# A change to a kernel

A Trainium2 kernel in raw Bass. Each change is traced through the code before it is run; then its result is given, and at the end why.

## The inputs

From the reference program:

~~~python
kernel_name = 'mk_xattn_ffn_d1_seqx_r4_1ec210'
~~~

The reference program's inputs, by name, type and shape:

~~~text
x: float32 [4, 512, 512]
ctx_512: float32 [4, 1601, 128]
L0_xattn_Wq: float32 [2048, 512]
L0_xattn_w_kc_q: float32 [16, 128, 384]
L0_xattn_w_kc_kv: float32 [16, 128, 128]
L0_xattn_W_qr: float32 [16, 384, 64]
L0_xattn_W_kr: float32 [16, 128, 64]
L0_xattn_Wo: float32 [512, 2048]
L0_ffn_router_w: float32 [512, 8]
L0_ffn_router_b: float32 [8]
L0_ffn_expert_w: float32 [8, 512, 512]
L0_ffn_expert_b: float32 [8, 512]
L0_ffn_proj_w: float32 [512, 512]
L0_ffn_proj_b: float32 [512]
L0_ffn_norm_w: float32 [512]
~~~

## The kernel

This version passes the check below. Parts that the changes do not touch are left out, as marked.

~~~python
from contextlib import ExitStack
import numpy as np
import concourse.bass as bass
from concourse import mybir
F32 = mybir.dt.float32
F32R = mybir.dt.float32r
U32 = mybir.dt.uint32
ACT = mybir.ActivationFunctionType
ALU = mybir.AluOpType
AX = mybir.AxisListType
P = 128
B, S, D = 4, 512, 512
L, C = 1601, 128
H, K, CQ, R = 16, 128, 384, 64
E = 8
LT = (L + P - 1) // P
LR = L - (LT - 1) * P
ST = S // P
KD = D // P
QT = CQ // P
CH = 402
CHUNKS = [(c * CH, min(CH, L + 1 - c * CH), min(CH, L - c * CH)) for c in range(4)]
GROUPS = [range(4 * g, min(4 * g + 4, LT)) for g in range(4)]
HW = S // 2
NT = B * ST
LN_EPS, RMS_EPS = 1e-5, 1e-6
WQ = D + CQ
OUT_STAGE = (2, 2, 3, 3)
AK = 2
EARLY = {"ew": [P, E * KD, D], "eb": [P, E, D], "pb": [P, D], "nw": [P, D], "x_norm": [P, D],
         "rw_in": [P, KD, E], "rb": [P, E], "lane": [P, E]}
class Place:
    def __init__(self, h, n, p, fold, stored=None, next_batch=None):
        self.h, self.n, self.p, self.fold, self.stored, self.next_batch = h, n, p, fold, stored, next_batch
    def has(self, d):
        return self.h is None or 0 <= self.h + d < H
def heads_of(eng, b, step, first=True, last=True):
    n0 = b * H
    for h in (0, 1):
        step(Place(h, n0 + h, h % 2, first, stored=None if first else b))
    with eng.Fori(1, H // 2 - 1) as i:
        for p in (0, 1):
            step(Place(None, n0 + i * 2 + p, p, first))
    for h in range(H - 2, H + 1):
        step(Place(h, n0 + h, h % 2, first, next_batch=None if last else b + 1))
def batches(eng, step):
    step(0, True, False)
    with eng.Fori(1, B - 1) as b:
        step(b, False, False)
    step(B - 1, False, True)
def build(nc, x, kv, w_first, w_fold, w_score, router_w, router_b, expert_w, expert_b, proj_w,
          proj_b, norm_w, rope_q, rope_k, iota, out):
    with ExitStack() as ctx:
        sem = lambda name: ctx.enter_context(nc.semaphore(name))
        x1_dram = nc.dram_tensor("x1_scratch", (P, NT, D), F32).ap()
        fold_g = nc.dram_tensor("g_scratch", (H, P, CQ), F32).ap()
        fold_o = nc.dram_tensor("wo_scratch", (H, P, D), F32).ap()
        x1_stored = sem("x1_stored")
        with ExitStack() as mem:
            early = {name: mem.enter_context(nc.sbuf_tensor("early_" + name, shape, F32))
                     for name, shape in EARLY.items()}
        everyone = lambda v: v.rearrange("(a n) -> a n", a=1).broadcast_to([P, v.shape[0]])
# ... lines 63 to 81 stand in the diff
        kv_in = shared.enter_context(nc.sbuf_tensor("kv_in", [P, LT, C], F32))
    xnT = pair("xnT", [P, KD, S])
    wq = pair("wq", [P, D])
    wr = pair("wr", [P, 2 * CQ])
    qk = pair("qk", [P, S])
    qr = pair("qr", [P, QT, S])
    x_next = sb("x_next", [P, ST, D])
    trig_k = sb("trig_k", [P, 2, LT, C // 2])
    cos_q = sb("cos_q", [P, QT, S])
    sin_q = sb("sin_q", [P, QT, S])
    straight = sb("straight", [P, QT, S])
    turned_q = sb("turned_q", [P, QT, S])
    with ExitStack() as shared:
        fold_in = shared.enter_context(nc.sbuf_tensor("fold_in", [P, C + D], F32))
        score_in = shared.enter_context(nc.sbuf_tensor("score_in", [R, CQ + C], F32))
    xn = [sb(f"xn{p}", [P, D]) for p in (0, 1)]
    sb("fold_rest", [P, C + D + CQ + C - 2 * D])
    wq_in = sb("wq_in", [P, D])
    wr_in = sb("wr_in", [P, 2 * CQ])
    kvT = pair("kvT", [P, LT * P])
    kvl = pair("kvl", [P, LT, C])
    wo = pair("wo", [P, D])
    qc = [pair(f"qc{p}", [P, S]) for p in (0, 1)]
    ctxT = pair("ctxT", [P, S])
    e32 = [sb(f"e32_{p}", [P, L + 1]) for p in (0, 1)]
    x1 = sb("x1", [P, ST, D])
    wo_in = sb("wo_in", [P, D])
    ident = sb("ident", [P, P])
# ... lines 110 to 116 stand in the diff
    var = sb("var", [P, ST])
    std = sb("std", [P, ST])
    rstd = sb("rstd", [P, ST])
# ... lines 120 to 122 left out
    eT = [pair(f"eT{f}", [P, LT, HW]) for f in (0, 1)]
    psum = lambda name, shape: mem.enter_context(nc.psum_tensor(name, shape, F32))
# ... lines 125 to 128 left out
    tables_in, kv_loaded, x_in = sem("tables_in"), sem("kv_loaded"), sem("x_in")
    rotary_in = sem("rotary_in")
    score_loaded, fold_loaded = sem("score_loaded"), sem("fold_loaded")
    made_g, made_o, copied_g, copied_o = sem("made_g"), sem("made_o"), sem("copied_g"), sem("copied_o")
    g_stored, o_stored = sem("g_stored"), sem("o_stored")
    wq_loaded, wr_loaded, wo_loaded = sem("wq_loaded"), sem("wr_loaded"), sem("wo_loaded")
    ident_zero, ident_ready, pad_ready = sem("ident_zero"), sem("ident_ready"), sem("pad_ready")
    stat_made, var_ready, eps_added, std_ready, rstd_ready, xn_ready = (sem("stat_made"), sem("var_ready"),
        sem("eps_added"), sem("std_ready"), sem("rstd_ready"), sem("xn_ready"))
    kv_mult, kv_roped, kv_hi, kv_lo = sem("kv_mult"), sem("kv_roped"), sem("kv_hi"), sem("kv_lo")
    pro_turned, pro_hi, pro_lo = sem("pro_turned"), sem("pro_hi"), sem("pro_lo")
# ... lines 140 to 146 stand in the diff
    qb_ready, rope_mult, rope_sum = sem("qb_ready"), sem("rope_mult"), sem("rope_sum")
    rope_hi, rope_lo = sem("rope_hi"), sem("rope_lo")
    qc_ready, qc_hi, qc_lo = sem("qc_ready"), sem("qc_hi"), sem("qc_lo")
    op_ready, op_done = sem("op_ready"), sem("op_done")
    f32 = lambda ap: ap.bitcast(F32)
    with nc.Block() as block:
        @block.sync
        def _(sp):
            one = lambda t, h: t[bass.ds(h, 1)].rearrange("a p n -> (a p) n")
            def load_inputs(b, first):
                if not first:
                    sp.wait_ge(op_done, b * 64 - 60)
                sp.dma_start(x_next[:], x[bass.ds(b, 1)].rearrange("a (t p) d -> p (a t) d", p=P)).then_inc(x_in, 16)
# ... lines 160 to 162 left out
                kv_b = kv[bass.ds(b, 1)]
                sp.dma_start(kv_in[:, 0:LT - 1, :], kv_b[:, 0:(LT - 1) * P].rearrange("a (t p) c -> p (a t) c", p=P)).then_inc(kv_loaded, 16)
                sp.dma_start(kv_in[0:LR, LT - 1, :], kv_b[:, (LT - 1) * P:L].rearrange("a p c -> (a p) c")).then_inc(kv_loaded, 16)
            def load_weights(b, first, last):
                if first:
                    return load_and_fold()
                def load_query(h, free):
                    sp.wait_ge(wq_lo, free)
                    sp.dma_start(wq_in[:], one(w_first, h)[:, 0:D]).then_inc(wq_loaded, 16)
                def load_rotary(h, free):
                    sp.wait_ge(wr_lo, free)
                    sp.dma_start(wr_in[:, 0:CQ], one(w_first, h)[:, D:WQ]).then_inc(wr_loaded, 16)
                    sp.dma_start(wr_in[:, CQ:2 * CQ], one(fold_g, h)).then_inc(wr_loaded, 16)
                def load_out(h, free):
                    sp.wait_ge(wo_lo, free)
                    sp.dma_start(wo_in[:], one(fold_o, h)).then_inc(wo_loaded, 16)
# ... lines 179 to 199 left out
            def load_and_fold():
# ... lines 201 to 209 left out
                def load_fold(h):
                    sp.wait_ge(made_o, h)
                    sp.dma_start(fold_in[:], one(w_fold, h)).then_inc(fold_loaded, 16)
                def store_g(h):
                    sp.wait_ge(copied_g, h + 1)
                    sp.dma_start(one(fold_g, h), wr_in[:, CQ:2 * CQ]).then_inc(g_stored, 16)
                def store_o(h):
                    sp.wait_ge(copied_o, h + 1)
                    sp.dma_start(one(fold_o, h), wo_in[:]).then_inc(o_stored, 16)
                def place(n, has):
# ... lines 220 to 228 left out
                sp.dma_start(wq_in[:], one(w_first, 0)[:, 0:D]).then_inc(wq_loaded, 16)
                sp.dma_start(wr_in[:, 0:CQ], one(w_first, 0)[:, D:WQ]).then_inc(wr_loaded, 16)
                sp.wait_ge(pro_turned, 4)
                sp.dma_start(score_in[:], one(w_score, 0)).then_inc(score_loaded, 16)
                sp.dma_start(fold_in[:], one(w_fold, 0)).then_inc(fold_loaded, 16)
# ... lines 234 to 241 left out
                place(0, at(0))
                with sp.Fori(1, H - 3) as n:
                    place(n, lambda d: True)
                for h in range(H - 3, H):
                    place(h, at(h))
                load_inputs(1, False)
                store_o(H - 1)
            load_inputs(0, True)
            sp.dma_start(cos_q[:], rope_q[0]).then_inc(tables_in, 16)
# ... lines 251 to 258 stand in the diff
            pool.wait_ge(ident_zero, 1)
            nc.gpsimd.affine_select(out=ident[:], in_=ident[:], compare_op=ALU.not_equal, fill=1.0, base=0,
                                    pattern=[[-1, P]], channel_multiplier=1).then_inc(ident_ready, 1)
            def low(out, full, high):
                return nc.gpsimd.tensor_tensor(out, full, f32(high), ALU.subtract)
            def first_low(n):
                pool.wait_ge(wq_hi, n + 1)
                low(wq[1][:], wq_in[:], wq[0][:]).then_inc(wq_lo, 1)
            def rotary_low(n):
                pool.wait_ge(wr_hi, n + 1)
                low(wr[1][:], wr_in[:], wr[0][:]).then_inc(wr_lo, 1)
            def rope(n, m):
                pool.wait_ge(rope_mult, n * 3 + max(2, m + 1))
                nc.gpsimd.tensor_tensor(straight[:, m, :], straight[:, m, :], turned_q[:, m, :], ALU.add).then_inc(rope_sum, 1)
            def rope_low(n, m):
                pool.wait_ge(rope_hi, n * 3 + (m + 1))
                low(qr[1][:, m, :], straight[:, m, :], qr[0][:, m, :]).then_inc(rope_lo, 1)
            def head(at):
# ... lines 277 to 279 left out
                if at.has(-1):
                    pool.wait_ge(wo_hi, n)
                    low(wo[1][:], wo_in[:], wo[0][:]).then_inc(wo_lo, 1)
# ... lines 283 to 301 left out
        def _(pe):
            def split_product(out, w, xx, first, last):
                nc.tensor.matmul(out, w[0], xx[0], start=first, stop=False)
                nc.tensor.matmul(out, w[0], xx[1], start=False, stop=False)
                return nc.tensor.matmul(out, w[1], xx[0], start=False, stop=last)
            def chain_a(n, part):
                if part[0] == 0:
                    pe.wait_ge(wq_lo, n + 1)
                for k in part:
                    w = [t[:, k * P:(k + 1) * P] for t in wq]
                    mm = split_product(item_bank[:], w, [t[:, k, :] for t in xnT], k == 0, k == KD - 1)
                if part[-1] == KD - 1:
                    mm.then_inc(qa_ready, 1)
            def chain_b(n, m):
                if m == 0:
                    pe.wait_ge(wr_lo, n + 1)
                    pe.wait_ge(qa_lo, n + 1)
                else:
# ... lines 320 to 322 left out
            def chain_c(n):
                pe.wait_ge(rope_mult, n * 3 + 3)
                for m in range(QT):
# ... lines 326 to 328 left out
                    mm = split_product(item_bank[:], w, [t[:, m, :] for t in qr], m == 0, m == QT - 1)
                mm.then_inc(qc_ready, 1)
            def scores(at, t, c):
# ... lines 332 to 334 left out
                if t > 0 or at.h != 0:
                    pe.wait_ge(exp_done, at.n * 16 + (4 * t + c - 3))
                q = [w[:, t * P:(t + 1) * P] for w in qc[at.p]]
                split_product(score_bank[:, c, 0:width], q, [k[:, lo:lo + width] for k in kvT], True, True).then_inc(scores_ready, 1)
            def turn(n, h, t, g, added=None):
                if g < 3:
                    last_key = min((GROUPS[g][-1] + 1) * P, L)
                    pe.wait_ge(exp_done, n * 16 + (4 * t + -(-last_key // CH)))
# ... lines 343 to 346 left out
                for i, lt in enumerate(GROUPS[g]):
                    rows = min(P, L - lt * P)
                    mm = nc.tensor.transpose(turn_bank[g % 2][0:rows, i, :], e32[t % 2][:, lt * P:lt * P + rows], ident[:])
                mm.then_inc(e_turned, 1)
            def fold_score(n, bank):
                pe.wait_ge(score_loaded, n * 16 + 16)
                for m in range(QT):
                    mm = nc.tensor.matmul(bank[:, m * P:(m + 1) * P], score_in[:, m * P:(m + 1) * P],
                                          score_in[:, CQ:CQ + C], start=True, stop=True)
                mm.then_inc(made_g, 1)
# ... lines 357 to 361 left out
            def context(n, half, part, first=False):
# ... lines 363 to 368 left out
                for lt in range(LT):
                    rows = min(P, L - lt * P)
                    mm = nc.tensor.matmul(out, kvl[kp][0:rows, lt, :], eT[half][ep][0:rows, lt, :],
                                          start=(part == 0 and lt == 0), stop=(part == 2 and lt == LT - 1))
                if part == 2:
                    mm.then_inc(pv_done, 1)
# ... lines 375 to 388 left out
            def outputs_before(n, t, bank, any_before):
                before, heads = (t - 1, 1) if t > 0 else (ST - 1, 2)
                those = [j for j in range(ST) if OUT_STAGE[j] == before and j % 2 == bank]
                return n * 4 + (those[-1] + 1 - heads * 4) if those and any_before else None
            def head(at):
                n = at.n
                for t in range(ST):
                    for c in range(4):
# ... lines 397 to 404 left out
                        if t == 0 and at.has(-1):
                            turn(n - 1, None, ST - 1, c, outputs_before(n, 0, c, at.has(-2)))
                    if t == 0:
                        if at.has(-1):
                            context(n - 1, 0, 2)
                            if at.fold:
                                fold_output(n - 1)
                        if at.has(1):
                            chain_a(n + 1, range(0, KD))
                    if t == 1:
                        if at.has(1):
                            chain_b(n + 1, 0)
                        if at.has(2) and at.fold:
                            pe.wait_ge(e_lo, n * 16 + 3)
# ... lines 419 to 442 left out
            def turn_inputs(b, first, g):
# ... lines 444 to 447 left out
                if g < 4:
                    pe.wait_ge(xn_ready, b * 4 + (g + 1))
                    for k in range(KD):
                        mm = nc.tensor.transpose(turn_bank[g % 2][:, k, :], xn[g % 2][:, k * P:(k + 1) * P], ident[:])
                else:
                    if g == 4:
                        pe.wait_ge(kv_roped, b * 2 + 2)
                    for i, lt in enumerate(GROUPS[g - 4]):
                        mm = nc.tensor.transpose(turn_bank[g % 2][:, i, :], kv_r[:, lt, :], ident[:])
                mm.then_inc(pro_turned, 1)
            def batch(b, first, last):
                n0 = b * H
                for g in range(4):
                    turn_inputs(b, first, g)
                pe.wait_ge(pro_lo, b * 8 + 4)
                chain_a(n0, range(KD))
                if first:
                    fold_score(0, ctx_bank)
                turn_inputs(b, first, 4)
                for m in range(QT):
                    chain_b(n0, m)
# ... lines 469 to 478 left out
        def _(act):
            def hi(out, in_):
                return nc.scalar.activation(out, in_, ACT.Copy)
            def chain_hi(n, m):
                act.wait_ge(rope_sum, n * 3 + (m + 1))
                hi(qr[0][:, m, :], straight[:, m, :]).then_inc(rope_hi, 1)
            def turn_hi(n, h, t, g):
# ... lines 486 to 490 left out
                hi(eT[half][0][0:rows, 4 * g:4 * g + k, (t % 2) * P:(t % 2 + 1) * P], turn_bank[g % 2][0:rows, 0:k, :]).then_inc(e_hi, 1)
            def query_weights_hi(n, first=False):
                act.wait_ge(wq_loaded, n * 16 + 16)
                if not first:
                    act.wait_ge(qa_ready, n)
                hi(wq[0][:], wq_in[:]).then_inc(wq_hi, 1)
            def rotary_weights_hi(n, fold, first=False):
# ... lines 498 to 504 left out
                hi(wr[0][:], wr_in[:]).then_inc(wr_hi, 1)
# ... lines 506 to 563 left out
            def batch(b, first, last):
# ... lines 565 to 574 left out
                act.wait_ge(qa_ready, n0 + 1)
                hi(qk[0][:], item_bank[:]).then_inc(qa_hi, 1)
# ... lines 577 to 586 left out
                hi(kvl[0][:], kv_r[:]).then_inc(kv_hi, 1)
                act.wait_ge(qc_ready, n0 + 1)
                hi(qc[0][0][:], item_bank[:]).then_inc(qc_hi, 1)
# ... lines 590 to 594 left out
            act.dma_start(x1_dram[:, B * ST - ST:B * ST, :], x1[:]).then_inc(x1_stored, 16)
        @block.vector
        def _(dve):
            def low(out, full, high):
                return nc.vector.tensor_tensor(out, full, f32(high), ALU.subtract)
            def chain_rope(n, m, first=False):
# ... lines 601 to 603 left out
                nc.vector.tensor_tensor(straight[:, m, :], item_bank[:], cos_q[:, m, :], ALU.mult)
                if m < 2:
                    nc.vector.tensor_tensor(turned_q[:, 1 - m, :], item_bank[:], sin_q[:, m, :], ALU.mult).then_inc(rope_mult, 1)
                else:
                    nc.vector.tensor_tensor(turned_q[64:P, m, :], item_bank[0:64, :], sin_q[0:64, m, :], ALU.mult)
                    nc.vector.tensor_tensor(turned_q[0:64, m, :], item_bank[64:P, :], sin_q[64:P, m, :], ALU.mult).then_inc(rope_mult, 1)
            def turn_lo(n, t, g):
                dve.wait_ge(e_hi, n * 16 + (4 * t + g + 1))
                half, k = t // 2, len(GROUPS[g])
                rows = P if g < 3 else LR
# ... lines 614 to 624 stand in the diff
                    dve.wait_ge(wr_lo, n)
                    dve.wait_ge(g_stored, n * 16)
# ... lines 627 to 633 left out
            def context_lo(n, half):
                dve.wait_ge(ctx_hi, n * 2 + (half + 1))
                cols = slice(half * HW, (half + 1) * HW)
                low(ctxT[1][:, cols], ctx_bank[:, cols], ctxT[0][:, cols]).then_inc(ctx_lo, 1)
            def add_output(n, p, j, first):
                dve.wait_ge(op_ready, n * 4 + (j + 1))
                if not first:
                    dve.wait_ge(op_done, n * 4 + (j - 3))
                out = turn_bank[j % 2][:].rearrange("p k c -> p (k c)")
                so_far = x_next if first else x1
                nc.vector.scalar_tensor_tensor(x1[:, j, :], out, recip[:, p, j:j + 1], so_far[:, j, :],
                                               ALU.mult, ALU.add).then_inc(op_done, 1)
            def norm_stats(b):
                dve.wait_ge(x_in, b * 16 + 16)
                for t in range(ST):
                    nc.vector.bn_stats(stats[:, t, :], x_next[:, t, :]).then_inc(stat_made, 1)
                dve.wait_ge(stat_made, b * 4 + 4)
                nc.vector.memset(rsum[:], 0.0)
                for t in range(ST):
                    nc.vector.bn_aggr(mv[:, t, :], stats[:, t, :]).then_inc(var_ready, 1)
                dve.wait_ge(var_ready, b * 4 + 4)
                nc.vector.tensor_scalar(var[:], mv[:, :, 1], LN_EPS, None, ALU.add).then_inc(eps_added, 1)
            def norm(b, t):
                if t == 0:
                    dve.wait_ge(std_ready, b + 1)
                    nc.vector.reciprocal(rstd[:], std[:]).then_inc(rstd_ready, 1)
# ... lines 660 to 662 left out
                nc.vector.tensor_scalar(xn[t % 2][:], x_next[:, t, :], mv[:, t, 0:1], rstd[:, t:t + 1],
                                        ALU.subtract, ALU.mult).then_inc(xn_ready, 1)
# ... lines 665 to 668 left out
            def rope_keys_products(b, first):
# ... lines 670 to 672 left out
                nc.vector.tensor_tensor(two(kv_t[:, :, 0:hc]), two(kv_in[:, :, hc:C]), trig(1, 0, fc), ALU.mult).then_inc(kv_mult, 1)
                nc.vector.tensor_tensor(two(kv_t[:, :, hc:C]), two(kv_in[:, :, 0:hc]), trig(1, fc, hc), ALU.mult).then_inc(kv_mult, 1)
                nc.vector.tensor_tensor(two(kv_r[:]), two(kv_in[:]), trig(0, 0, hc), ALU.mult).then_inc(kv_mult, 1)
            def rope_keys_sums(b):
                dve.wait_ge(kv_mult, b * 3 + 3)
                nc.vector.tensor_tensor(kv_r[:, :, 0:hc], kv_r[:, :, 0:hc], kv_t[:, :, 0:hc], ALU.subtract).then_inc(kv_roped, 1)
                nc.vector.tensor_tensor(kv_r[:, :, hc:C], kv_r[:, :, hc:C], kv_t[:, :, hc:C], ALU.add).then_inc(kv_roped, 1)
            def head(at):
                n = at.n
                for t in range(ST):
                    if t == 2 and at.has(-1):
                        context_lo(n - 1, 1)
                    for c, (_, _, width) in enumerate(CHUNKS):
                        if at.has(0):
                            dve.wait_ge(scores_ready, n * 16 + (4 * t + c + 1))
                            nc.vector.tensor_reduce(mx[:, c:c + 1], score_bank[:, c, 0:width], AX.X, ALU.max).then_inc(max_part, 1)
                        if t > 0 and at.has(0):
                            turn_lo(n, t - 1, c)
                        if t == 0 and at.has(-1):
                            turn_lo(n - 1, ST - 1, c)
# ... lines 693 to 702 stand in the diff
                            if at.fold:
                                copy_o(n - 1)
                        if at.has(1):
                            dve.wait_ge(qa_hi, n + 2)
                            low(qk[1][:], item_bank[:], qk[0][:]).then_inc(qa_lo, 1)
# ... lines 708 to 714 left out
                    if t == 2:
                        if at.has(1):
                            chain_rope(n + 1, 2)
                        if at.has(-1):
                            if at.h == 1 and at.stored is not None:
                                dve.wait_ge(x1_stored, at.stored * 16)
# ... lines 721 to 726 left out
                    if t == 3:
                        if at.has(1):
                            dve.wait_ge(qc_hi, n + 2)
                            low(qc[1 - at.p][1][:], item_bank[:], qc[1 - at.p][0][:]).then_inc(qc_lo, 1)
# ... lines 731 to 733 left out
                    if t == 0 and at.h == H - 1 and at.next_batch is not None:
                        dve.wait_ge(qa_ready, n + 1)
# ... lines 736 to 749 left out
            def first_rope(n, m):
                dve.wait_ge(rope_mult, n * 3 + max(2, m + 1))
                nc.vector.tensor_tensor(straight[:, m, :], straight[:, m, :], turned_q[:, m, :], ALU.add).then_inc(rope_sum, 1)
            def batch(b, first, last):
# ... lines 754 to 762 left out
                low(qk[1][:], item_bank[:], qk[0][:]).then_inc(qa_lo, 1)
# ... lines 764 to 777 left out
                low(qr[1][:, 2, :], straight[:, 2, :], qr[0][:, 2, :]).then_inc(rope_lo, 1)
                dve.wait_ge(qc_hi, n0 + 1)
                low(qc[0][1][:], item_bank[:], qc[0][0][:]).then_inc(qc_lo, 1)
# ... lines 781 to 783 left out
                low(kvl[1][:], kv_r[:], kvl[0][:]).then_inc(kv_lo, 1)
# ... lines 785 to 788 left out
            norm(0, 0)
            norm(0, 1)
# ... lines 791 to 797 stand in the diff
    with ExitStack() as whole:
        pw_in = whole.enter_context(nc.sbuf_tensor("pw_in", [P, KD, D], F32))
    pw_lo = sb("pw_lo", [P, KD, D], F32R)
# ... lines 801 to 807 stand in the diff
    ident = sb("ident2", [P, P])
    x_res, z, y = sb("x_res", [P, D]), sb("z", [P, D]), sb("y", [P, D])
    hid = [sb(f"hid{i}", [P, D]) for i in (0, 1)]
    z_res = [sb(f"z_res{p}", [P, D]) for p in (0, 1)]
    comb = [sb(f"comb{p}", [P, D]) for p in (0, 1)]
    small = sb("small", [P, 64])
    col = lambda i, n=1: small[:, i:i + n]
    stats, mv, var, std, rstd = col(0, 6), col(6, 2), col(8), col(9), col(10)
    ss, ms, rms, rrms = col(11), col(12), col(13), col(14)
    diff, ratio, den, w1, w2, idxf = col(15), col(16), col(17), col(18), col(19), col(20, 2)
    logits, top, hot1, hot2 = col(24, 8), col(32, 8), col(40, 8), col(48, 8)
    idx = sb("idx", [P, 8], U32)
    full_w = [sb(f"full_w{p}", [P, E]) for p in (0, 1)]
    psum = lambda name, shape: mem.enter_context(nc.psum_tensor(name, shape, F32))
    hid_bank = [psum(f"hid_bank{i}", [P, D]) for i in range(4)]
    comb_bank, z_bank = psum("comb_bank", [P, KD, P]), psum("z_bank", [P, KD, P])
    proj_bank, router_bank = psum("proj_bank", [P, D]), psum("router_bank", [P, D])
    names = """pw_in w_hi w_lo rw_hi rw_lo xn_in res_in res_ready id_zero id_ready
        z_stat z_mv z_var z_std z_rstd z_ready z_turned z_hi z_lo routed route_step diff_ready ratio_ready
# ... lines 827 to 833 stand in the diff
        def _(sp):
            x1_rows = x1_dram
            sp.wait_ge(x1_stored, 16 * B)
            sp.dma_start(pw_in[:], proj_w).then_inc(s["pw_in"], 16)
            def load_norm(n):
                sp.wait_ge(s["z_ready"], n)
                sp.dma_start(x_norm[:], x1_rows[:, bass.ds(n, 1)].rearrange("p a d -> p (a d)")).then_inc(s["xn_in"], 16)
            load_norm(1)
            with sp.Fori(2, NT) as n:
                load_norm(n)
        @block.gpsimd
        def _(pool):
            nc.gpsimd.memset(ident[:], 0.0).then_inc(s["id_zero"], 1)
            pool.wait_ge(s["id_zero"], 1)
            nc.gpsimd.affine_select(out=ident[:], in_=ident[:], compare_op=ALU.not_equal, fill=1.0, base=0,
                                    pattern=[[-1, P]], channel_multiplier=1).then_inc(s["id_ready"], 1)
            pool.wait_ge(experts_in, EARLY_DMAS)
            x1_rows = x1_dram
            out_rows = out.rearrange("b s d -> (b s) d").rearrange("(n p) d -> p n d", p=P)
            one = lambda v, n: v[:, bass.ds(n, 1)].rearrange("p a d -> p (a d)")
            def store(n):
                pool.wait_ge(s["fin_ready"], n + 1)
                pool.wait_ge(s["res_in"], n * 16 + 16)
                nc.gpsimd.tensor_tensor(y[:], y[:], x_res[:], ALU.add).then_inc(s["out_ready"], 1)
                pool.wait_ge(s["out_ready"], n + 1)
                pool.dma_start(one(out_rows, n), y[:]).then_inc(s["out_stored"], 16)
            pool.wait_ge(s["z_ready"], 1)
            nc.gpsimd.tensor_tensor(z_res[0][:], z[:], pb[:], ALU.add).then_inc(s["res_ready"], 1)
            pool.dma_start(x_res[:], x1_rows[:, 0, :]).then_inc(s["res_in"], 16)
            pool.wait_ge(s["z_ready"], 2)
            nc.gpsimd.tensor_tensor(z_res[1][:], z[:], pb[:], ALU.add).then_inc(s["res_ready"], 1)
            with pool.Fori(0, NT // 2 - 1) as i:
                for p in (0, 1):
                    n = i * 2 + p
                    store(n)
                    pool.dma_start(x_res[:], one(x1_rows, n + 1)).then_inc(s["res_in"], 16)
                    pool.wait_ge(s["z_ready"], n + 3)
                    nc.gpsimd.tensor_tensor(z_res[p][:], z[:], pb[:], ALU.add).then_inc(s["res_ready"], 1)
            store(NT - 2)
            pool.dma_start(x_res[:], x1_rows[:, NT - 1, :]).then_inc(s["res_in"], 16)
            store(NT - 1)
            pool.wait_ge(s["out_stored"], 16 * NT)
        @block.tensor
        def _(pe):
            def split_product(out_ap, w, xx, first, last):
# ... lines 879 to 881 left out
            def turn(bank, src, done):
                for k in range(KD):
                    mm = nc.tensor.transpose(bank[:, k, :], src[:, k * P:(k + 1) * P], ident[:])
                mm.then_inc(done, 1)
            def over_width(bank, w, x_of, done):
                for k in range(KD):
                    mm = split_product(bank, [t[:, k, :] for t in w], x_of(k), k == 0, k == KD - 1)
                mm.then_inc(done, 1)
            def turn_z(n):
                pe.wait_ge(s["z_ready"], n + 1)
# ... lines 892 to 898 stand in the diff
                    if at.has(0):
                        if at.h == 0:
                            pe.wait_ge(s["w_lo"], e + 1)
                        if at.h != 0 or e >= 4:
                            pe.wait_ge(s["hid_added"], n * E + (e - 3))
                        over_width(hid_bank[e % 4][:], zT[p], lambda k: [t[:, e * KD + k, :] for t in ew], s["hid_ready"])
                    if e == 2 and at.has(-1):
                        pe.wait_ge(s["comb_step"], n * E)
# ... lines 907 to 909 left out
                    if e == 4 and at.has(-1):
                        if at.h == 1:
                            pe.wait_ge(s["w_lo"], E + 1)
                        pe.wait_ge(s["comb_lo"], n)
                        over_width(proj_bank[:], combT, lambda k: [t[:, k, :] for t in pw], s["projected"])
# ... lines 915 to 918 left out
            pe.wait_ge(s["rw_lo"], 1)
# ... lines 920 to 922 left out
        def _(act):
            def hi(out_ap, in_):
                return nc.scalar.activation(out_ap, in_, ACT.Copy)
            def z_root(n):
                act.wait_ge(s["z_var"], n + 1)
                nc.scalar.activation(std, var, ACT.Sqrt).then_inc(s["z_std"], 1)
            def z_high(n, p):
                act.wait_ge(s["z_turned"], n + 1)
                hi(zT[p][0][:], z_bank[:]).then_inc(s["z_hi"], 1)
            def ratio_of(n):
                act.wait_ge(s["diff_ready"], n + 1)
                nc.scalar.activation(ratio, diff, ACT.Exp).then_inc(s["ratio_ready"], 1)
            def tile(at):
                n, p = at.n, at.p
                for e in range(E):
                    if at.has(0):
                        act.wait_ge(s["hid_added"], n * E + (e + 1))
# ... lines 940 to 945 stand in the diff
                    if e == 4 and at.has(1):
                        z_high(n + 1, 1 - p)
# ... lines 948 to 950 left out
                    if e == 6 and at.has(1):
                        ratio_of(n + 1)
                    if e == 6 and at.has(-1):
                        act.wait_ge(s["ms_ready"], n)
                        nc.scalar.activation(rms, ms, ACT.Sqrt).then_inc(s["rms_ready"], 1)
# ... lines 956 to 974 stand in the diff
        def _(dve):
            def low(out_ap, full, high):
                return nc.vector.tensor_tensor(out_ap, full, f32(high), ALU.subtract)
            def z_stats(n):
                if not (isinstance(n, int) and n == 0):
                    dve.wait_ge(s["xn_in"], n * 16)
                nc.vector.bn_stats(stats, x_norm[:]).then_inc(s["z_stat"], 1)
                dve.wait_ge(s["z_stat"], n + 1)
                nc.vector.memset(col(56), 0.0)
                nc.vector.bn_aggr(mv, stats).then_inc(s["z_mv"], 1)
                dve.wait_ge(s["z_mv"], n + 1)
                nc.vector.tensor_scalar(var, small[:, 7:8], LN_EPS, None, ALU.add).then_inc(s["z_var"], 1)
            def z_norm(n):
                dve.wait_ge(s["z_std"], n + 1)
                nc.vector.reciprocal(rstd, std).then_inc(s["z_rstd"], 1)
# ... lines 990 to 992 left out
                nc.vector.tensor_scalar(z[:], x_norm[:], small[:, 6:7], rstd, ALU.subtract, ALU.mult).then_inc(s["z_ready"], 1)
            def z_low(n, p):
                dve.wait_ge(s["z_hi"], n + 1)
                low(zT[p][1][:], z_bank[:], zT[p][0][:]).then_inc(s["z_lo"], 1)
# ... lines 997 to 1021 stand in the diff
                dve.wait_ge(s["act_done"], n * E + (e + 1))
                w = full_w[p][:, e:e + 1]
                if e == 0:
                    dve.wait_ge(s["weights_ready"], n + 1)
                    nc.vector.tensor_scalar(comb[p][:], hid[0][:], w, None, ALU.mult).then_inc(s["comb_step"], 1)
                else:
                    dve.wait_ge(s["comb_step"], n * E + e)
                    nc.vector.scalar_tensor_tensor(comb[p][:], hid[e % 2][:], w, comb[p][:], ALU.mult, ALU.add).then_inc(s["comb_step"], 1)
            def tile(at):
                n, p = at.n, at.p
                for e in range(E):
                    if at.has(0):
                        dve.wait_ge(s["hid_ready"], n * E + (e + 1))
                        if at.h != 0 or e >= 2:
                            dve.wait_ge(s["comb_step"], n * E + (e - 1))
                        nc.vector.tensor_tensor(hid[e % 2][:], hid_bank[e % 4][:], eb[:, e, :], ALU.add).then_inc(s["hid_added"], 1)
                        if e >= 1:
# ... lines 1039 to 1044 stand in the diff
                        dve.wait_ge(s["comb_hi"], n)
                        low(combT[1][:], comb_bank[:], combT[0][:]).then_inc(s["comb_lo"], 1)
                    if e == 4 and at.has(1):
                        z_low(n + 1, 1 - p)
                    if e == 5 and at.has(-1):
# ... lines 1050 to 1053 left out
                        nc.vector.tensor_tensor(y[:], proj_bank[:], z_res[1 - p][:], ALU.add).then_inc(s["y_ready"], 1)
                    if e == 6 and at.has(-1):
                        dve.wait_ge(s["squared"], n)
                        nc.vector.tensor_scalar(ms, ss, 1.0 / D, RMS_EPS, ALU.mult, ALU.add).then_inc(s["ms_ready"], 1)
                    if e == 5 and at.has(2):
                        z_stats(n + 2)
# ... lines 1060 to 1063 left out
                    if e == 7 and at.has(-1):
                        dve.wait_ge(s["rms_ready"], n)
                        nc.vector.reciprocal(rrms, rms).then_inc(s["rrms_ready"], 1)
                        dve.wait_ge(s["rrms_ready"], n)
                        nc.vector.scalar_tensor_tensor(y[:], y[:], rrms, nw[:], ALU.mult, ALU.mult).then_inc(s["fin_ready"], 1)
                if at.has(0):
                    combine(at, E - 1)
            def weights_low(e):
# ... lines 1072 to 1083 stand in the diff
            heads_of(dve, 0, tile)
def _rope(length, dim):
    inv = np.float32(1.0) / np.float32(10000.0) ** (np.arange(0, dim, 2, dtype=np.float32) / np.float32(dim))
    f = np.arange(length, dtype=np.float32)[:, None] * inv[None, :].astype(np.float32)
    return np.repeat(np.sin(f), 2, axis=-1), np.repeat(np.cos(f), 2, axis=-1)
def _layout(inputs):
    a = {k: np.asarray(v) for k, v in inputs.items()}
    order = np.r_[0:128, 192:320, 128:192, 320:384]
    wq = a["L0_xattn_Wq"].reshape(H, K, KD, P).transpose(0, 3, 2, 1).reshape(H, P, D)
# ... lines 1093 to 1105 left out
    ew = a["L0_ffn_expert_w"].reshape(E, KD, P, D).transpose(0, 2, 1, 3)
    pw = a["L0_ffn_proj_w"].reshape(KD, P, D).transpose(1, 0, 2)
    rw = a["L0_ffn_router_w"].reshape(KD, P, E).transpose(1, 0, 2)
# ... lines 1109 to 1113 left out
def kernel(**inputs):
# ... lines 1115 to 1118 left out
    args = [nc.dram_tensor(k, v.shape, mybir.dt.from_np(v.dtype), kind="ExternalInput").ap()
            for k, v in arrays.items()]
    args.append(nc.dram_tensor("out_dram", (B, S, D), F32, kind="ExternalOutput").ap())
    build(nc, *args)
    return _run(nc, [arrays], core_ids=[0]).results[0]["out_dram"]
~~~

## The check

Each version is built for the chip and then run in the instruction-level simulator with its race detector on. The run must end, and the outputs must be finite and agree with the reference within bounds. A version can fail by a data race, a semaphore race, a deadlock, NaN or inf, wrong values, a read of memory that it has not written, or a refusal by the build. The simulator fills memory that was never written with NaN and refuses most reads of bytes that still belong to an earlier tile. The race detector takes semaphore waits and drains, with what follows from them, as order. Queue order serves between TensorE's matmuls and transposes, except in the row-tile case below; on another engine it does not order a compute instruction's write after an earlier compute instruction's read, whatever the distance. It also counts as data races, when nothing orders them, two engines on one PSUM bank and 32-partition quadrant, reads included; two matmuls from different row tiles of one tiling mode into one bank and quadrant; and two Pool instructions in which different Q7 cores both read or both write the same 16 partitions, the cores being counted from each operand's start partition. A wait on an engine's compute instruction covers its earlier compute instructions. Most reads of SBUF or PSUM bytes last written under another tensor's name are refused, padding included.

## Change 1, to the kernel above

~~~diff
--- before.py
+++ after.py
@@ -63,19 +63,22 @@
         expert_inputs = [(early["x_norm"][:], x1_dram[:, 0, :]), (early["rw_in"][:], router_w),
                          (early["lane"][:], iota), (early["rb"][:], everyone(router_b)),
                          (early["pb"][:], everyone(proj_b)), (early["nw"][:], everyone(norm_w))]
+        experts_in = sem("experts_in")
+        weights_in = [sem(f"expert_weights_in{e}") for e in range(E)]
         for e in range(E):
-            expert_inputs.append((early["ew"][:, e * KD:(e + 1) * KD, :], expert_w[e]))
             expert_inputs.append((early["eb"][:, e, :], everyone(expert_b[e])))
-        experts_in = sem("experts_in")
+        expert_inputs = [(place, src, experts_in) for place, src in expert_inputs]
+        for e in range(E):
+            expert_inputs.append((early["ew"][:, e * KD:(e + 1) * KD, :], expert_w[e], weights_in[e]))
         with ExitStack() as mem:
             attention(nc, mem, sem, x, kv, w_first, w_fold, w_score, fold_g, fold_o, rope_q, rope_k,
-                      x1_dram, x1_stored, expert_inputs, experts_in)
+                      x1_dram, x1_stored, expert_inputs)
         with ExitStack() as mem:
             kept = [mem.enter_context(nc.sbuf_tensor("kept_" + name, shape, F32R if name == "ew" else F32))
                     for name, shape in EARLY.items()]
-            experts(nc, mem, sem, x1_dram, x1_stored, early, kept[0], experts_in, proj_w, out)
+            experts(nc, mem, sem, x1_dram, x1_stored, early, kept[0], experts_in, weights_in, proj_w, out)
 def attention(nc, mem, sem, x, kv, w_first, w_fold, w_score, fold_g, fold_o, rope_q, rope_k, x1_dram,
-              x1_stored, expert_inputs, experts_in):
+              x1_stored, expert_inputs):
     sb = lambda name, shape, dt=F32: mem.enter_context(nc.sbuf_tensor(name, shape, dt))
     pair = lambda name, shape: (sb(name + "_hi", shape, F32R), sb(name + "_lo", shape, F32R))
     with ExitStack() as shared:
@@ -110,7 +113,7 @@
     mx = sb("mx", [P, 4])
     nmax = sb("nmax", [P, 2, ST])
     sums = sb("sums", [P, 2, ST, 4])
-    rsum = sb("rsum", [P, 1])
+    rsum = sb("rsum", [P, ST])
     recip = sb("recip", [P, 2, ST])
     stats = sb("stats", [P, ST, 6])
     mv = sb("mv", [P, ST, 2])
@@ -140,7 +143,7 @@
     wq_hi, wq_lo, wo_hi, wo_lo = sem("wq_hi"), sem("wq_lo"), sem("wo_hi"), sem("wo_lo")
     wr_hi, wr_lo = sem("wr_hi"), sem("wr_lo")
     scores_ready, max_part, nmax_ready = sem("scores_ready"), sem("max_part"), sem("nmax_ready")
-    exp_done, sum_done, recip_done = sem("exp_done"), sem("sum_done"), sem("recip_done")
+    exp_done, sum_done = sem("exp_done"), sem("sum_done")
     e_turned, e_hi, e_lo = sem("e_turned"), sem("e_hi"), sem("e_lo")
     pv_done, ctx_hi, ctx_lo = sem("pv_done"), sem("ctx_hi"), sem("ctx_lo")
     qa_ready, qa_hi, qa_lo = sem("qa_ready"), sem("qa_hi"), sem("qa_lo")
@@ -251,8 +254,8 @@
             sp.dma_start(sin_q[:], rope_q[1]).then_inc(tables_in, 16)
             batches(sp, load_weights)
             sp.wait_ge(qc_lo, B * H)
-            for place, src in expert_inputs:
-                sp.dma_start(place, src).then_inc(experts_in, 16)
+            for place, src, arrived in expert_inputs:
+                sp.dma_start(place, src).then_inc(arrived, 16)
         @block.gpsimd
         def _(pool):
             nc.gpsimd.memset(ident[:], 0.0).then_inc(ident_zero, 1)
@@ -614,11 +617,11 @@
                 cols = slice((t % 2) * P, (t % 2 + 1) * P)
                 low(eT[half][1][0:rows, 4 * g:4 * g + k, cols], turn_bank[g % 2][0:rows, 0:k, :],
                     eT[half][0][0:rows, 4 * g:4 * g + k, cols]).then_inc(e_lo, 1)
-            def reciprocal(n, p, t):
-                dve.wait_ge(exp_done, n * 16 + (4 * t + 4))
-                nc.vector.tensor_reduce(rsum[:], sums[:, p, t, :], AX.X, ALU.add).then_inc(sum_done, 1)
-                dve.wait_ge(sum_done, n * 4 + (t + 1))
-                nc.vector.reciprocal(recip[:, p, t:t + 1], rsum[:]).then_inc(recip_done, 1)
+            def reciprocal(n, p):
+                dve.wait_ge(exp_done, n * 16 + 16)
+                nc.vector.tensor_reduce(rsum[:], sums[:, p], AX.X, ALU.add).then_inc(sum_done, 1)
+                dve.wait_ge(sum_done, n + 1)
+                nc.vector.reciprocal(recip[:, p], rsum[:])
             def copy_g(n, bank):
                 dve.wait_ge(made_g, n + 1)
                 if not (isinstance(n, int) and n == 0):
@@ -693,10 +696,8 @@
                     if at.has(0):
                         dve.wait_ge(max_part, n * 16 + (4 * t + 4))
                         nc.vector.tensor_reduce(nmax[:, at.p, t:t + 1], mx[:], AX.X, ALU.max, negate=True).then_inc(nmax_ready, 1)
-                    if t > 0 and at.has(0):
-                        reciprocal(n, at.p, t - 1)
-                    if t == 0 and at.has(-1):
-                        reciprocal(n - 1, 1 - at.p, ST - 1)
+                    if t == 1 and at.has(-1):
+                        reciprocal(n - 1, 1 - at.p)
                     if t == 0:
                         if at.has(-1):
                             context_lo(n - 1, 0)
@@ -791,7 +792,7 @@
             dve.wait_ge(rotary_in, 16)
             rope_keys_products(0, True)
             batches(dve, batch)
-def experts(nc, mem, sem, x1_dram, x1_stored, early, ew_lo, experts_in, proj_w, out):
+def experts(nc, mem, sem, x1_dram, x1_stored, early, ew_lo, experts_in, weights_in, proj_w, out):
     sb = lambda name, shape, dt=F32: mem.enter_context(nc.sbuf_tensor(name, shape, dt))
     pair = lambda name, shape: (sb(name + "_hi", shape, F32R), sb(name + "_lo", shape, F32R))
     ew = (sb("ew_hi", [P, E * KD, D], F32R), ew_lo)
@@ -801,7 +802,7 @@
     pw = (sb("pw_hi", [P, KD, D], F32R), pw_lo)
     whole_weights = lambda e: pw_in[:] if e == E else early["ew"][:, e * KD:(e + 1) * KD, :]
     split_weights = lambda e: tuple(w[:] for w in pw) if e == E else tuple(w[:, e * KD:(e + 1) * KD, :] for w in ew)
-    rw = pair("rw", [P, KD, E])
+    rw = sb("rw", [P, KD, 2, E], F32R)
     zT = [pair(f"zT{p}", [P, KD, P]) for p in (0, 1)]
     combT = pair("combT", [P, KD, P])
     eb, pb, nw, rb, rw_in, lane, x_norm = (early[name] for name in ("eb", "pb", "nw", "rb", "rw_in", "lane", "x_norm"))
@@ -827,7 +828,7 @@
         weights_ready hid_ready hid_added act_done comb_step comb_turned comb_hi comb_lo projected
         y_ready squared ms_ready rms_ready rrms_ready fin_ready out_ready out_stored""".split()
     s = {name: sem("x_" + name) for name in names}
-    EARLY_DMAS = 16 * (6 + 2 * E)
+    EARLY_DMAS = 16 * (6 + E)
     f32 = lambda ap: ap.bitcast(F32)
     with nc.Block() as block:
         @block.sync
@@ -892,7 +893,12 @@
                 turn(z_bank, z, s["z_turned"])
             def route(n, p):
                 pe.wait_ge(s["z_lo"], n + 1)
-                over_width(router_bank[:, 0:E], zT[p], lambda k: [t[:, k, :] for t in rw], s["routed"])
+                for k in range(KD):
+                    nc.tensor.matmul(router_bank[:, 0:2 * E], zT[p][0][:, k, :], rw[:, k].rearrange("p a e -> p (a e)"),
+                                     start=k == 0, stop=False)
+                    mm = nc.tensor.matmul(router_bank[:, 0:E], zT[p][1][:, k, :], rw[:, k, 0, :],
+                                          start=False, stop=k == KD - 1)
+                mm.then_inc(s["routed"], 1)
             def tile(at):
                 n, p = at.n, at.p
                 for e in range(E):
@@ -940,6 +946,8 @@
                         nc.scalar.activation(hid[e % 2][:], hid[e % 2][:], ACT.Silu).then_inc(s["act_done"], 1)
                         if at.h == 0 and e + 3 <= E:
                             weights_high(e + 3)
+                        if at.h == 0 and e == 1:
+                            z_root(1)
                     if e == 2 and at.has(-1):
                         act.wait_ge(s["comb_turned"], n)
                         hi(combT[0][:], comb_bank[:]).then_inc(s["comb_hi"], 1)
@@ -956,19 +964,15 @@
                     if e == 6 and at.has(2):
                         z_root(n + 2)
             def weights_high(e):
-                if e == 0:
-                    act.wait_ge(experts_in, EARLY_DMAS)
-                if e == E:
-                    act.wait_ge(s["pw_in"], 16)
+                act.wait_ge(s["pw_in"] if e == E else weights_in[e], 16)
                 hi(split_weights(e)[0], whole_weights(e)).then_inc(s["w_hi"], 1)
             act.wait_ge(experts_in, EARLY_DMAS)
-            hi(rw[0][:], rw_in[:]).then_inc(s["rw_hi"], 1)
+            hi(rw[:, :, 0, :], rw_in[:]).then_inc(s["rw_hi"], 1)
             z_root(0)
             z_high(0, 0)
             weights_high(0)
+            ratio_of(0)
             weights_high(1)
-            z_root(1)
-            ratio_of(0)
             weights_high(2)
             heads_of(act, 0, tile)
         @block.vector
@@ -997,25 +1001,26 @@
             def pick(n):
                 def step(i, ins):
                     ins.then_inc(s["route_step"], 1)
-                    dve.wait_ge(s["route_step"], n * 9 + (i + 1))
+                    dve.wait_ge(s["route_step"], n * 10 + (i + 1))
                 dve.wait_ge(s["routed"], n + 1)
-                step(0, nc.vector.tensor_tensor(logits, router_bank[:, 0:E], rb[:], ALU.add))
+                step(0, nc.vector.tensor_tensor(logits, router_bank[:, E:2 * E], rb[:], ALU.add))
+                step(1, nc.vector.tensor_tensor(logits, router_bank[:, 0:E], logits, ALU.add))
                 nc.vector.memset(col(57), 0.0)
-                step(1, nc.vector.max(top, logits))
+                step(2, nc.vector.max(top, logits))
                 nc.vector.tensor_tensor(diff, small[:, 33:34], small[:, 32:33], ALU.subtract).then_inc(s["diff_ready"], 1)
-                step(2, nc.vector.max_index(idx[:], top, logits))
-                step(3, nc.vector.tensor_copy(idxf, idx[:, 0:2]))
+                step(3, nc.vector.max_index(idx[:], top, logits))
+                step(4, nc.vector.tensor_copy(idxf, idx[:, 0:2]))
                 nc.vector.tensor_scalar(hot1, lane[:], small[:, 20:21], None, ALU.is_equal)
-                step(4, nc.vector.tensor_scalar(hot2, lane[:], small[:, 21:22], None, ALU.is_equal))
+                step(5, nc.vector.tensor_scalar(hot2, lane[:], small[:, 21:22], None, ALU.is_equal))
             def weigh(n, p):
                 def step(i, ins):
                     ins.then_inc(s["route_step"], 1)
-                    dve.wait_ge(s["route_step"], n * 9 + (i + 1))
+                    dve.wait_ge(s["route_step"], n * 10 + (i + 1))
                 dve.wait_ge(s["ratio_ready"], n + 1)
-                step(5, nc.vector.tensor_scalar(den, ratio, 1.0, None, ALU.add))
-                step(6, nc.vector.reciprocal(w1, den))
-                step(7, nc.vector.tensor_tensor(w2, ratio, w1, ALU.mult))
-                step(8, nc.vector.tensor_scalar(hot1, hot1, w1, None, ALU.mult))
+                step(6, nc.vector.tensor_scalar(den, ratio, 1.0, None, ALU.add))
+                step(7, nc.vector.reciprocal(w1, den))
+                step(8, nc.vector.tensor_tensor(w2, ratio, w1, ALU.mult))
+                step(9, nc.vector.tensor_scalar(hot1, hot1, w1, None, ALU.mult))
                 nc.vector.scalar_tensor_tensor(full_w[p][:], hot2, w2, hot1, ALU.mult, ALU.add).then_inc(s["weights_ready"], 1)
             def combine(at, e):
                 n, p = at.n, at.p
@@ -1039,6 +1044,8 @@
                             combine(at, e - 1)
                         if at.h == 0 and e + 2 <= E:
                             weights_low(e + 2)
+                        if at.h == 0 and e == 1:
+                            z_stats(1)
                     if e == 2 and at.has(1):
                         z_norm(n + 1)
                     if e == 2 and at.has(-1):
@@ -1072,12 +1079,11 @@
                 dve.wait_ge(s["w_hi"], e + 1)
                 low(split_weights(e)[1], whole_weights(e), split_weights(e)[0]).then_inc(s["w_lo"], 1)
             dve.wait_ge(s["rw_hi"], 1)
-            low(rw[1][:], rw_in[:], rw[0][:]).then_inc(s["rw_lo"], 1)
+            low(rw[:, :, 1, :], rw_in[:], rw[:, :, 0, :]).then_inc(s["rw_lo"], 1)
             z_stats(0)
             z_norm(0)
             z_low(0, 0)
             weights_low(0)
-            z_stats(1)
             pick(0)
             weigh(0, 0)
             weights_low(1)
~~~

### Trace

1. The diff in order.
   - Expert inputs: `experts_in` now counts the small loads, and eight semaphores `weights_in[e]` take one `ew` load each.
   - `rsum` grows from [P,1] to [P,ST].
   - `recip_done` goes.
   - The SP loop increments the `arrived` semaphore of each entry.
   - `reciprocal(n, p)` does all four query tiles at once, and moves to `t == 1` of the next place.
   - `rw` becomes one tensor [P,KD,2,E].
   - `EARLY_DMAS` becomes 16*(6+E).
   - `route` issues two matmuls per k, of 16 and 8 columns.
   - `z_root(1)` and `z_stats(1)` move into tile 0 at `e == 1`. `ratio_of(0)` moves before `weights_high(1)`.
   - `pick` gains a step, so `route_step` counts 10 per tile.

2. Expert loads. The list starts with x_norm, rw_in, lane, rb, pb and nw, which is 6, plus 8 `eb` rows: 14 DMAs, 224 increments. `EARLY_DMAS` = 16*14 = 224. Can a wait pass with one load missing? Every printed wait on `experts_in` asks the full 224. Each `weights_in[e]` receives one DMA, and `weights_high(e)` waits 16, which the Trainium skill's DMA page gives as the value at which all data has landed. DVE's `weights_low(e)` waits `w_hi` e+1, which follows ACT's wait. DVE reads `eb`, `rw_in` and `x_norm` after `rw_hi` 1, itself after ACT's `experts_in` wait. Pool waits 224 itself.

3. Can `low` into `kept_ew` meet a load still in flight? `weights_low(0)` writes only slots 0 to 3 of `ew`. Loads 1 to 7 target slots 4 to 31, so the bytes are disjoint. The last argument, `whole_weights(e)`, still reads under the `early_ew` name, which the DMA wrote. This closes.

4. Space. Attention up to `wq_in` is 16384+4096+6144+4096+12288+8192+6656+4*6144+4096+512+2048 = 89088. Then come wr_in 3072, kvT 13312, kvl 13312, wo 4096, qc 8192, ctxT 4096, e32 12816, x1 8192, wo_in 2048 and ident 512, giving 158736. The small tensors with rsum at 16 take 400, giving 159136. eT adds 53248: 212384. Against about 208 KiB, a few hundred bytes remain. Growth is 12 bytes, or none if tensors are padded to 32. Lines 120 to 122 are left out, so the total rests on what they hold. The early region ends at byte 88256, far below rsum, so its overlay does not move.

5. The new `reciprocal`. `sums[:, p]` is [P,4,4] reduced over X to [P,4], matching `rsum[:]` and `recip[:, p]`. It waits `exp_done` n*16+16, and `sum_done` is n+1 with one increment per head. For n=0 it runs in place 1, for n=63 in the last extra place. Counts agree.

6. Overwrites. ACT writes `sums[:, p]` again two heads later, after an `nmax_ready` that DVE raises after this reduce. `rsum` is rewritten one place later, after a `max_part` self-wait. `norm_stats`'s memset of `rsum` follows a `stat_made` self-wait and is itself covered by `var_ready`. These close.

7. Who orders `recip` before `add_output`? The reciprocal carries no increment. In a place with `has(0)`, DVE at t=2 runs `dve.wait_ge(max_part, n * 16 + (4 * t + 4))`, whose increments come from DVE instructions after the reciprocal, so earlier ones are covered before output 0.

8. The extra place h=H has no `max_part` wait. There the order is the reciprocal at t=1, then `context_lo(n - 1, 1)` at t=2, then `op_ready` waits for outputs 0 and 1. The first half's `ctx_lo` is raised at t=0, before the reciprocal; formerly it came after it. Does `op_ready` imply the second half's `ctx_lo`? PE's output function stands in lines 375 to 388, left out. If it asks only the first half, this read has queue order with one DVE instruction, `context_lo`, between. The Trainium skill's VectorE page says a same-engine read needs a semaphore, and measured one intervening instruction as removing the stale value. This stays the weak place, undecided by printed lines.

9. Router. For k=0 the 16-column matmul starts and sets bits of columns 0 to 15; the 8-column one adds onto columns 0 to 7. k=1..3 accumulate. Columns 0:8 hold hi*hi + lo*hi, and 8:16 hold hi*lo. Both halves together equal the old three products. Columns 8:16 never see `stop=True` on a matmul of their own; the PSUM page says that `last_mm` has no observable effect on hardware. `rw[:, k]` is 16 contiguous elements. `routed` rises on the last matmul, covering all.

10. `pick`. Step 0 reads columns E:2E plus `rb`, step 1 columns 0:E plus `logits`: one PSUM input each, with a self-wait between. Steps 0 to 5 and 6 to 9 make 10; tile 0 ends at 10, tile 15 at 160. The next `route` waits a `z_lo` raised after these reads.

11. Moves. DVE e=1: `combine(0)` needs `act_done` 1, `weights_low(3)` needs `w_hi` 4 from ACT's e=0, then `z_stats(1)` raises `z_var` 2. ACT e=1: silu, `weights_high(4)`, then `z_root(1)` on `z_var` 2. DVE e=2 needs `act_done` 2 and `w_hi` 5, both before `z_root(1)`, then `z_norm(1)` on `z_std` 2. No cycle. `z_stats(2)` at e=5 keeps the count order.

12. Start-up: ACT waits `diff_ready` after `weights_high(0)`. DVE reaches `pick(0)` needing nothing from ACT later than `w_hi` 1, and `routed`. `weigh` then gets `ratio_ready`, and `weights_low(1)` follows `w_hi` 2. No cycle.

13. Weighing: counts, shapes and waits agree throughout. The riskiest access is the read of `recip` in the extra place. In ordinary places `max_part` closes it; in the extra place it depends on unseen PE waits. A data race there is the only likely failure; passing is somewhat more probable.

Verdict before the run: it passes the check (chance of passing: 60 in 100).

### Result

The version failed with a data race.

~~~text
RaceCondition: Single-core race (core 0)
READ(recip) without proper synchronization with prior op WRITE(recip) which is DVE instruction #926, but this READ is only synchronized with DVE instructions through #925.
Prior Instruction I-10159 : DVE Reciprocal wait:S[sum_done]>=16 out=[dt.float32@recip_set+4:[[8, 128], [1, 4]]] in=[dt.float32@rsum_set:[[4, 128], [1, 4]]] 
Current Instruction I-10164 : DVE TensorScalarPtr wait:S[op_done]>=57 out=[dt.float32@x1_set:[[2048, 128], [1, 512]]] in=[dt.float32@turn_bank0_set:[[512, 128], [1, 512]], dt.float32@recip_set+4:[[8, 128], [1, 1]], dt.float32@x1_set:[[2048, 128], [1, 512]]] op0=AluOpType.mult reverse0=False op1=AluOpType.add reverse1=False apply_transpose=False is_tensor_scalar_addr=False is_scalar_tensor_tensor=True is_tensor_tensor_scan=False negate_second_output=False  update:S[op_done]++1
~~~

## Trying a fix

Step 8 found it. `sum_done` at 16 makes #926 the reciprocal of head 15, in batch 0's extra place; `op_done` at 57 = 15*4 - 3 is its output 0, ordered only through #925. One cure is to give the reciprocal its own increment, counted before every read.

~~~diff
--- before.py
+++ after.py
@@ -144,5 +144,5 @@
     wr_hi, wr_lo = sem("wr_hi"), sem("wr_lo")
     scores_ready, max_part, nmax_ready = sem("scores_ready"), sem("max_part"), sem("nmax_ready")
-    exp_done, sum_done = sem("exp_done"), sem("sum_done")
+    exp_done, sum_done, recip_done = sem("exp_done"), sem("sum_done"), sem("recip_done")
     e_turned, e_hi, e_lo = sem("e_turned"), sem("e_hi"), sem("e_lo")
     pv_done, ctx_hi, ctx_lo = sem("pv_done"), sem("ctx_hi"), sem("ctx_lo")
@@ -622,5 +622,5 @@
                 nc.vector.tensor_reduce(rsum[:], sums[:, p], AX.X, ALU.add).then_inc(sum_done, 1)
                 dve.wait_ge(sum_done, n + 1)
-                nc.vector.reciprocal(recip[:, p], rsum[:])
+                nc.vector.reciprocal(recip[:, p], rsum[:]).then_inc(recip_done, 1)
             def copy_g(n, bank):
                 dve.wait_ge(made_g, n + 1)
@@ -641,4 +641,5 @@
             def add_output(n, p, j, first):
                 dve.wait_ge(op_ready, n * 4 + (j + 1))
+                dve.wait_ge(recip_done, n + 1)
                 if not first:
                     dve.wait_ge(op_done, n * 4 + (j - 3))
~~~

Each head raises `recip_done` once, at t=1, and its outputs come at t=2 and t=3 and wait n+1, so the count is already due and cannot deadlock. The next head raises it only after these waits. No SBUF is added, and one semaphore returns. The remaining risk is a fault hidden behind this one, chiefly in the router matmuls of 16 and 8 columns or the moved expert steps, whose printed orders agree. Chance of passing: 80 in 100.

The patched version passed the check.

The pass confirms that `recip_done` orders the write before its reads. The patched version was not run on a chip. The patch cures the fault and keeps every part of the change except the dropped semaphore. "Counted before every read" asks more than is needed: a wait before a head's output 0 covers its later outputs, so those waits are met already. The calls of `add_output` stand in left-out lines; that they come at t = 2 and t = 3 is read from `OUT_STAGE`, and the pass agrees with it.

## Why change 1 failed

The deciding rule is the check's: only waits and drains, with what follows from them, order a DVE read after a DVE write. In ordinary places the `max_part` wait at t = 2 follows the reciprocal and covers it; with h = H, `at.has(0)` skips it.

The old code took the last reciprocal at t = 0, ahead of the `ctx_lo` increment of `context_lo(n - 1, 0)`, which likely protected it through `op_ready`.

On a chip (not run) `context_lo(n - 1, 1)` lies between; the Trainium skill's VectorE page measured one intervening DVE op as removing stale reads, which is no guarantee.

The trace in hindsight. Step 8 reached the exact access and then left it: "This stays the weak place, undecided by printed lines." It also weighed "one intervening instruction as removing the stale value", a chip measurement, where the race detector takes only waits and drains as order.

The printed lines lean to failure. The reciprocal had lost its increment, but nothing had waited on it: the diff removes the declaration of `recip_done` and no wait on it, and the version still builds. The cover was lost by the move. The only later DVE increment in the printed lines that could carry it before output 0 in the extra place is that of `context_lo(n - 1, 1)`. With `HW = S // 2`, output 0 uses columns of the first half, whose `ctx_lo` is raised at t = 0. The `op_done` wait at j = 0 names n*4 - 3, a write of the previous head.

Step 13's "counts, shapes and waits agree throughout" was false for the waits: it left this read to unseen PE waits and put passing ahead, although no printed wait closed the read. Step 7 holds for ordinary places, and the patched version's pass bears out the counts of the rest of the change under this check. Step 3 calls `whole_weights(e)` the last argument of `low`; it is the middle one, which changes nothing in the outcome.

To carry over. When a change moves a producer past the increment that used to cover it, find a wait that covers it in every place of the loop, the drain place with skipped waits included; an instruction in between does not satisfy this race detector.
